# Embedding, relative-position attention and token-shift gated feed-forward over 128 sequences

A Trainium2 kernel in raw Bass, and a series of changes to it. Each change is traced through the code, then its result is given.

The kernel handles 128 sequences of 128 tokens as 32 groups of four. One call of `order` lists named steps over 41 slots, and `run` lets each engine execute the names in its own table. While one group is in attention, the feed-forward of the group before, the embedding and projections of the next and the row fetch of the one after are interleaved. Products go to eight PSUM banks, each with a full and an empty counter; banks 6 and 7 use `full_e`/`empty_e` and `full_m`/`empty_m`. Buffers such as `rows`, `mrows`, `normT`, `h2` and `xrk` (also `oav`) are reused, ordered by counters whose thresholds grow linearly with the group number.

## The inputs

The reference program's inputs, by name, type and shape:

~~~text
x: int32 [128, 128]
mask_BS_i1_0: int32 [128, 128]
L0_tok_word_emb: float32 [30522, 256]
L0_tok_pos_emb: float32 [128, 256]
L0_tok_type_emb: float32 [2, 256]
L0_tok_gamma: float32 [256]
L0_tok_beta: float32 [256]
L0_attn_Wq: float32 [256, 256]
L0_attn_Wk: float32 [256, 256]
L0_attn_Wv: float32 [256, 256]
L0_attn_Eq: float32 [129, 16]
L0_attn_Ek: float32 [129, 16]
L0_attn_Ev: float32 [129, 16]
L0_ffn_W_r: float32 [256, 256]
L0_ffn_W_k: float32 [256, 256]
L0_ffn_W_v: float32 [256, 256]
L0_ffn_mu_r: float32 [256]
L0_ffn_mu_k: float32 [256]
~~~

## The kernel

This version passes the check below.

~~~python
import concourse.bass as bass
from concourse import mybir
from contextlib import ExitStack
fp32 = mybir.dt.float32
bf16 = mybir.dt.bfloat16
i32 = mybir.dt.int32
ALU = mybir.AluOpType
ACT = mybir.ActivationFunctionType
P = 128
B, S, D = 128, 128, 256
H, HD = 16, 16
R = 64
GB = 4
NG = B // GB
TOK = GB * S
HB = H * GB
CT = D // P
NPART = 3
SLOTS = 6
TW = 2 * S - 1
VW = HD + 1
Q_PART = (0, 0, 0, 1, 1, 2)
K_PART = (0, 1, 2, 0, 1, 0)
KR = SLOTS * HD
KR1 = KR + NPART
RC = 8
NRC = S // RC
LAG = 4
RQ_ON_SCALAR = (3, 6, 9, 10, 11, 14)
SCALE = 1.0 / HD ** 0.5
LOWEST = -3.4028234e38
EPS_EMBED, EPS_NORM = 1e-12, 1e-5
def tower_kernel(nc, ids, types, word, pos, typ, gamma, beta, wq, wk, wv, eq, ek, ev,
                 wr_t, wk_t, wv_t, mu_r, mu_k, out):
    ctx = ExitStack()
    with ctx:
        def sb(name, shape, dt=fp32):
            return ctx.enter_context(nc.sbuf_tensor(name, shape, dt))
        def sem(name):
            return ctx.enter_context(nc.semaphore(name))
        rk = sb("rk", [P, HB * S])
        rq = sb("rq", [P, HB * S])
        qs = [sb(f"qs{i}", [P, HB * S], bf16) for i in range(2)]
        ks = [sb(f"ks{i}", [P, HB * S], bf16) for i in range(2)]
        vx = sb("vx", [P, GB * H * VW])
        h = [sb(f"h{i}", [P, GB * D]) for i in range(2)]
        h2 = sb("h2", [P, GB * D])
        rows = sb("rows", [P, GB * D])
        mrows = sb("mrows", [P, GB * D])
        normT = sb("normT", [P, CT * GB * (S + 1)])
        parts = sb("parts", [P, NPART * CT * TOK], bf16)
        pv = sb("pv", [P, TOK])
        ot = sb("ot", [P, HB * VW])
        orel = sb("orel", [P, HD * HB])
        xrk = sb("xrk", [P, 2 * CT * TOK])
        xr, xk = xrk[:, 0:CT * TOK], xrk[:, CT * TOK:]
        kact = xr
        oav = xrk
        avt = sb("avt", [P, S * HD])
        ekw = sb("ekw", [P, TW], bf16)
        eqw = sb("eqw", [P, TW], bf16)
        w_q, w_k, w_v, w_r, w_fk, w_fv = (sb(n, [P, CT * D]) for n in
                                          ("w_q", "w_k", "w_v", "w_r", "w_fk", "w_fv"))
        ident = sb("ident", [P, P])
        pos0 = sb("pos0", [P, D])
        dtype_ = sb("dtype_", [P, D])
        gam = sb("gam", [P, D])
        bet = sb("bet", [P, D])
        mur = sb("mur", [P, CT])
        muk = sb("muk", [P, CT])
        omur = sb("omur", [P, CT])
        omuk = sb("omuk", [P, CT])
        neghalf = sb("neghalf", [P, GB])
        idt = sb("idt", [P, GB], i32)
        tyt = sb("tyt", [P, GB], i32)
        tyf = sb("tyf", [P, GB])
        bn = [sb(f"bn{i}", [P, GB * 6]) for i in range(3)]
        mv = [sb(f"mv{i}", [P, GB * 2]) for i in range(3)]
        rstd = [sb(f"rstd{i}", [P, GB]) for i in range(3)]
        mx = sb("mx", [P, HB])
        rden = sb("rden", [P, HB])
        ekf = rk[0:HD, 0:TW]
        ekr = rk[0:HD, TW:2 * TW]
        eqf = rk[0:HD, 2 * TW:3 * TW]
        prod = rk[0:HD, 3 * TW:4 * TW]
        rest = rk[0:HD, 4 * TW:5 * TW]
        ones = rk[0:HD, 5 * TW:5 * TW + 1]
        pp = rk[0:1, 6 * TW:7 * TW]
        k_tab = qs[0][0:HD, 0:NPART * TW]
        q_tab = qs[1][0:HD, 0:NPART * TW]
        pp_tab = ks[0][0:1, 0:NPART * TW]
        ps = [ctx.enter_context(nc.psum_tensor(f"ps{i}", [P, 512], fp32)) for i in range(8)]
        ev_wide = nc.dram_tensor("ev_wide", [TW, HD], fp32, kind="Internal")
        q_dram = nc.dram_tensor("q_dram", [NPART, D, TOK], bf16, kind="Internal").ap()
        k_dram = nc.dram_tensor("k_dram", [NPART, D, TOK], bf16, kind="Internal").ap()
        o_dram = nc.dram_tensor("o_dram", [S, HD, HB], fp32, kind="Internal").ap()
        rk3 = rk[:, :].rearrange("p (n l) -> p n l", l=S)
        rq3 = rq[:, :].rearrange("p (n m) -> p n m", m=S)
        qs3 = [t[:, :].rearrange("p (n l) -> p n l", l=S) for t in qs]
        ks3 = [t[:, :].rearrange("p (n l) -> p n l", l=S) for t in ks]
        vx4 = vx[:, :].rearrange("p (b h c) -> p b h c", b=GB, c=VW)
        nT = normT[:, :].rearrange("p (n s) -> p n s", s=S + 1)
        parts3 = parts[:, :].rearrange("p (k t) -> p k t", k=NPART)
        ot3 = ot[:, :].rearrange("p (n c) -> p n c", c=VW)
        ot4 = ot[:, :].rearrange("p (b h c) -> p b h c", b=GB, c=VW)
        const_in = sem("const_in")
        setup_v = sem("setup_v")
        setup_g = sem("setup_g")
        pp_sum = sem("pp_sum")
        slots_in = sem("slots_in")
        wide_out = sem("wide_out")
        full = [sem(f"full{i}") for i in range(6)]
        empty = [sem(f"empty{i}") for i in range(6)]
        full_e = sem("full_e")
        empty_e = sem("empty_e")
        full_m = sem("full_m")
        empty_m = sem("empty_m")
        ids_in = sem("ids_in")
        words_in = sem("words_in")
        pos_added = sem("pos_added")
        tyf_ready = sem("tyf_ready")
        x_ready = sem("x_ready")
        stats = [sem(f"stats{i}") for i in range(3)]
        meanvar = [sem(f"meanvar{i}") for i in range(3)]
        eps_added = [sem(f"eps_added{i}") for i in range(3)]
        rstd_ready = [sem(f"rstd_ready{i}") for i in range(3)]
        normed = [sem(f"normed{i}") for i in range(3)]
        scaled = sem("scaled")
        h_ready = sem("h_ready")
        part0 = sem("part0")
        part1 = sem("part1")
        part2 = sem("part2")
        q_out = [sem(f"q_out{e}") for e in range(CT)]
        k_out = [sem(f"k_out{e}") for e in range(CT)]
        q_in = sem("q_in")
        k_in = sem("k_in")
        centred = sem("centred")
        exp_done = sem("exp_done")
        oav_out = sem("oav_out")
        orel_in = sem("orel_in")
        rden_ready = sem("rden_ready")
        o_sum = sem("o_sum")
        h2_ready = sem("h2_ready")
        o_norm = sem("o_norm")
        mixed = sem("mixed")
        squared = sem("squared")
        gated = sem("gated")
        result = sem("result")
        stored = sem("stored")
        passed = sem("passed")
        N_CONST = 16 * (6 + 5 + 2 + 2 + 1)
        N_SETUP_G = 5
        N_SETUP_V = 4 + 3 + 3 * 5 + 1 + 2 + 2 + 2
        EPS = (EPS_EMBED, EPS_NORM, EPS_NORM)
        USES = (12, 12, 17, 17, 9, 9)
        AV_BANK = (4, 5, 2, 3)
        EMBED_USES = ("t0", "t1", "q0", "q1", "k0", "k1", "v0", "v1")
        MIX_USES = ("t0", "t1", "r0", "r1", "k0", "k1", "v0", "v1")
        def n_rel(g, bank, c):
            return g * USES[bank] + c // 2
        def n_logit(g, u):
            return g * USES[2] + NRC // 2 + u // 2
        def n_probT(g, u):
            return g * USES[4] + u // 2
        def n_pv(g, q):
            return g * USES[0] + NRC // 2 + q
        def n_av(g, c):
            return (g + 1) * USES[AV_BANK[c]] - 1
        def n_embed(g, use):
            return g * len(EMBED_USES) + EMBED_USES.index(use)
        def n_mix(g, use):
            return g * len(MIX_USES) + MIX_USES.index(use)
        def rk_bank(c):
            return (0, 2)[c % 2]
        def rq_bank(c):
            return (1, 3)[c % 2]
        def past(g, n=1):
            return not isinstance(g, int) or g >= n
        def apart(eng):
            eng.sem_inc(passed, 1)
        MIX_AT = ((8, "combine"), (8, "residual"), (15, "stats2"), (15, "root2"), (16, "apply2"),
                  (16, "turn2", 0), (17, "turn2_out", 0), (17, "turn2", 1), (18, "turn2_out", 1),
                  (18, "mix_r"), (19, "mix_k"),
                  (19, "gate", 0), (20, "gate_out", 0), (21, "gate", 1), (22, "gate_out", 1),
                  (25, "key", 0), (26, "key_out", 0), (27, "square", 0), (28, "key", 1), (29, "key_out", 1),
                  (30, "square", 1),
                  (31, "value", 0), (32, "value_out", 0), (33, "value", 1), (34, "value_out", 1), (35, "store"))
        VALUES_AT = ((2, "v", 0), (4, "v_out", 0), (5, "v", 1), (7, "v_out", 1))
        EMBED_AT = ((4, "apply0"), (16, "gamma"), (17, "beta"), (18, "stats1"), (18, "root1"), (19, "apply1"),
                    (21, "turn1", 0), (22, "turn1_out", 0), (22, "turn1", 1), (23, "turn1_out", 1),
                    (23, "q", 0), (24, "q_out", 0), (25, "q_parts", 0), (24, "q", 1), (25, "q_out", 1), (26, "q_parts", 1),
                    (26, "k", 0), (27, "k_out", 0), (28, "k_parts", 0), (27, "k", 1), (28, "k_out", 1), (29, "k_parts", 1))
        ROWS_AT = ((28, "fetch"), (30, "gather", 0), (31, "gather", 1), (33, "gather", 2), (34, "gather", 3),
                   (36, "position"), (37, "type"), (39, "stats0"), (40, "root0"))
        STEPS_AT = dict(mix=MIX_AT, values=VALUES_AT, embed=EMBED_AT, rows=ROWS_AT)
        AHEAD = {x[1]: d for what, d in (("mix", -1), ("values", 0), ("embed", 1), ("rows", 2)) for x in STEPS_AT[what]}
        PRODUCTS = ("turn2", "gate", "key", "value", "turn1", "q", "k", "v")
        def order(*kinds):
            attend = "attend" in kinds
            steps = []
            for slot in range(NRC + H + LAG + 5):
                here = [tuple(x) for kind, steps_at in STEPS_AT.items() for at, *x in steps_at
                        if kind in kinds and at == slot]
                u = slot - NRC
                v, c = u - LAG, u - LAG - H
                if attend and u >= 0:
                    if u % 2 and 3 <= u < H + 3:
                        steps.append(("exp", (u - 3) // 2))
                    if 0 < u <= H:
                        steps.append(("centre", u - 1))
                    if 0 < v <= H:
                        steps.append(("prob_out", v - 1))
                    if v >= 5 and v % 4 == 1:
                        steps.append(("weigh_out", v // 4 - 1))
                    if v >= 6 and v % 4 == 2:
                        steps.append(("turn_out", v // 4 - 1))
                    if c > 0:
                        steps.append(("weigh_rel_out", c - 1))
                steps += [x for x in here if x[0] not in PRODUCTS]
                if attend:
                    if u < 0:
                        steps.append(("relative", slot))
                    elif u < H:
                        steps.append(("logits", u))
                    if 0 <= v < H:
                        steps.append(("probT", v))
                    if v >= 4 and v % 4 == 0 and v <= H:
                        steps.append(("weigh", v // 4 - 1))
                    if v >= 5 and v % 4 == 1:
                        steps.append(("turn", v // 4 - 1))
                    if 0 <= c < 4:
                        steps.append(("weigh_rel", c))
                steps += [x for x in here if x[0] in PRODUCTS]
            return steps
        def run(steps, table, g):
            for name, *arg in steps:
                if name in table:
                    d = AHEAD.get(name, 0)
                    table[name](g[0] + d, (g[1] + d) % 2, *arg)
        def pipeline(eng, table):
            everything = order("rows", "embed", "values", "attend", "mix")
            run(order("rows"), table, (-2, 0))
            run(order("rows", "embed"), table, (-1, 1))
            run(order("rows", "embed", "values", "attend"), table, (0, 0))
            with eng.Fori(0, NG // 2 - 2) as t:
                for i in (1, 2):
                    run(everything, table, (t * 2 + i, i % 2))
            run(everything, table, (NG - 3, 1))
            run(order("embed", "values", "attend", "mix"), table, (NG - 2, 0))
            run(order("values", "attend", "mix"), table, (NG - 1, 1))
            run(order("mix"), table, (NG, 0))
        block = ctx.enter_context(nc.Block())
        @block.sync
        def _(sp):
            def load(dst, src):
                sp.dma_start(dst, src).then_inc(const_in, 16)
            for dst, src in ((w_q, wq), (w_k, wk), (w_v, wv), (w_r, wr_t), (w_fk, wk_t), (w_fv, wv_t)):
                load(dst[:, :].rearrange("p (c n) -> p c n", c=CT), src.rearrange("(c p) n -> p c n", p=P))
            load(pos0[:, :], pos)
            load(gam[:, :], bass.AP(gamma.tensor, 0, [[0, P], [1, D]]))
            load(bet[:, :], bass.AP(beta.tensor, 0, [[0, P], [1, D]]))
            load(mur[:, :], mu_r)
            load(muk[:, :], mu_k)
            load(rows[:, 0:D], bass.AP(typ.tensor, 0, [[0, P], [1, D]]))
            load(rows[:, D:2 * D], bass.AP(typ.tensor, D, [[0, P], [1, D]]))
            load(ekf[:, R - 1:3 * R], ek)
            load(eqf[:, R - 1:3 * R], eq)
            wide = ev_wide.ap()
            sp.dma_start(wide[0:R - 1, :], bass.AP(ev.tensor, 0, [[0, R - 1], [1, HD]])).then_inc(wide_out, 16)
            sp.dma_start(wide[R - 1:3 * R, :], ev).then_inc(wide_out, 16)
            sp.dma_start(wide[3 * R:TW, :], bass.AP(ev.tensor, 2 * R * HD, [[0, R - 1], [1, HD]])).then_inc(wide_out, 16)
            sp.wait_ge(wide_out, 48)
            load(avt[:, :], bass.AP(ev_wide, 0, [[HD, P], [1, S * HD]]))
            sp.wait_ge(setup_v, N_SETUP_V)
            for s in range(SLOTS):
                sp.dma_start(ekw[s * HD:(s + 1) * HD, :], k_tab[:, K_PART[s] * TW:(K_PART[s] + 1) * TW]).then_inc(slots_in, 16)
                sp.dma_start(eqw[s * HD:(s + 1) * HD, :], q_tab[:, Q_PART[s] * TW:(Q_PART[s] + 1) * TW]).then_inc(slots_in, 16)
            for s in range(NPART):
                sp.dma_start(eqw[KR + s:KR + s + 1, :], pp_tab[:, s * TW:(s + 1) * TW]).then_inc(slots_in, 16)
            sp.wait_ge(slots_in, 16 * (2 * SLOTS + NPART))
            def fetch(g, par):
                if past(g):
                    sp.wait_ge(words_in, 16 * GB * g)
                if past(g):
                    sp.wait_ge(tyf_ready, g)
                    apart(sp)
                sp.dma_start(idt[:, :], ids[g]).then_inc(ids_in, 16)
                sp.dma_start(tyt[:, :], types[g]).then_inc(ids_in, 16)
            def parts_to_dram(g, e, dram, n_parts, out_done, in_done):
                if e == 0 and past(g):
                    sp.wait_ge(in_done, 16 * SLOTS * g)
                    apart(sp)
                sp.wait_ge(part2, n_parts)
                sp.dma_start(dram.rearrange("k (c p) t -> c p k t", p=P)[e],
                             parts3[:, :, e * TOK:(e + 1) * TOK]).then_inc(out_done[e], 16)
            def parts_to_slots(g, dram, slots, part_of, out_done, in_done):
                for e in range(CT):
                    sp.wait_ge(out_done[e], 16 * (g + 1))
                for s in range(SLOTS):
                    sp.dma_start(slots[s * HD:(s + 1) * HD, :].rearrange("p (n t) -> p n t", t=TOK),
                                 dram[part_of[s]].rearrange("(n d) t -> d n t", d=HD)).then_inc(in_done, 16)
            def q_parts(g, par, e):
                parts_to_dram(g, e, q_dram, 4 * g + e + 1, q_out, q_in)
                if e == 1:
                    parts_to_slots(g, q_dram, qs[par], Q_PART, q_out, q_in)
            def k_parts(g, par, e):
                parts_to_dram(g, e, k_dram, 4 * g + 2 + e + 1, k_out, k_in)
                if e == 1:
                    parts_to_slots(g, k_dram, ks[par], K_PART, k_out, k_in)
            def weigh_rel_out(g, par, c):
                if c == 0 and past(g):
                    sp.wait_ge(orel_in, 16 * g)
                    apart(sp)
                sp.wait_ge(empty[AV_BANK[c]], n_av(g, c) + 1)
                apart(sp)
                for j in range(4):
                    l = 32 * j + 8 * c
                    sp.dma_start(o_dram[l:l + 8].rearrange("l d n -> d l n"),
                                 oav[32 * j:32 * j + HD, 512 * c:512 * (c + 1)].rearrange("d (l n) -> d l n", n=HB)
                                 ).then_inc(oav_out, 16)
                if c == 3:
                    sp.wait_ge(oav_out, 256 * (g + 1))
                    if past(g):
                        sp.wait_ge(o_sum, g)
                        apart(sp)
                        sp.wait_ge(stored, 16 * g)
                        apart(sp)
                    sp.dma_start(orel[:, :], o_dram.rearrange("l d n -> l (d n)")).then_inc(orel_in, 16)
            def store(g, par):
                sp.wait_ge(result, 2 * (g + 1))
                apart(sp)
                sp.dma_start(out[g], h2[:, :].rearrange("p (b n) -> p b n", b=GB)).then_inc(stored, 16)
            pipeline(sp, dict(fetch=fetch, q_parts=q_parts, k_parts=k_parts, weigh_rel_out=weigh_rel_out, store=store))
            sp.wait_ge(stored, 16 * NG)
        @block.gpsimd
        def _(pool):
            gps = nc.gpsimd
            gps.memset(ident[:, :], 0.0).then_inc(setup_g, 1)
            pool.wait_ge(setup_g, 1)
            gps.affine_select(out=ident[:, :], in_=ident[:, :], compare_op=ALU.not_equal, fill=1.0, base=0,
                              pattern=[[-1, P]], channel_multiplier=1).then_inc(setup_g, 1)
            gps.memset(neghalf[:, :], -0.5).then_inc(setup_g, 1)
            gps.memset(normT[:, :], 0.0).then_inc(setup_g, 1)
            gps.memset(vx[:, :], 1.0).then_inc(setup_g, 1)
            pool.wait_ge(setup_g, N_SETUP_G)
            pool.wait_ge(const_in, N_CONST)
            pool.wait_ge(setup_v, N_SETUP_V)
            def inverse_root(kind, g):
                pool.wait_ge(meanvar[kind], GB * (g + 1))
                apart(pool)
                gps.tensor_scalar(rstd[kind][:, :], mv[kind][:, 1::2], EPS[kind], None, ALU.add).then_inc(eps_added[kind], 1)
                pool.wait_ge(eps_added[kind], g + 1)
                gps.tensor_tensor(rstd[kind][:, :], rstd[kind][:, :], neghalf[:, :], ALU.pow).then_inc(rstd_ready[kind], 1)
            rows3 = rows[:, :].rearrange("p (b n) -> p b n", b=GB)
            def gather(g, par, b):
                if b == 0:
                    pool.wait_ge(ids_in, 32 * (g + 1))
                    if past(g):
                        pool.wait_ge(part2, 4 * g)
                        apart(pool)
                gps.indirect_dma_start(rows[:, b * D:(b + 1) * D], None, word,
                                       bass.IndirectOffsetOnAxis(ap=idt[:, b:b + 1], axis=0)).then_inc(words_in, 16)
            def position(g, par):
                pool.wait_ge(words_in, 16 * GB * (g + 1))
                gps.tensor_tensor(rows3, rows3, pos0[:, :].unsqueeze(1).broadcast_to([P, GB, D]), ALU.add)\
                   .then_inc(pos_added, 1)
            def gamma_(g, par):
                pool.wait_ge(normed[0], GB * (g + 1))
                if past(g, 2):
                    pool.wait_ge(h2_ready, g - 1)
                h3 = h[par][:, :].rearrange("p (b n) -> p b n", b=GB)
                gps.tensor_tensor(h3, rows3, gam[:, :].unsqueeze(1).broadcast_to([P, GB, D]), ALU.mult).then_inc(scaled, 1)
            def beta_(g, par):
                pool.wait_ge(scaled, g + 1)
                h3 = h[par][:, :].rearrange("p (b n) -> p b n", b=GB)
                gps.tensor_tensor(h3, h3, bet[:, :].unsqueeze(1).broadcast_to([P, GB, D]), ALU.add).then_inc(h_ready, 1)
            def centre(g, par, u):
                pool.wait_ge(empty[2 + u % 2], n_logit(g, u) + 1)
                part = rq3[:, GB * u:GB * (u + 1), :]
                gps.tensor_tensor(part, part, mx[:, GB * u:GB * (u + 1)].unsqueeze(2).broadcast_to([P, GB, S]),
                                  ALU.subtract).then_inc(centred, 1)
            def residual(g, par):
                pool.wait_ge(o_norm, g + 1)
                gps.tensor_tensor(h2[:, :], h2[:, :], h[par][:, :], ALU.add).then_inc(h2_ready, 1)
            def square(g, par, e):
                pool.wait_ge(empty_m, n_mix(g, f"k{e}") + 1)
                t = kact[:, e * TOK:(e + 1) * TOK]
                gps.tensor_tensor(t, t, t, ALU.mult).then_inc(squared, 1)
            pipeline(pool, dict(gather=gather, position=position, root0=lambda g, par: inverse_root(0, g),
                                gamma=gamma_, beta=beta_, root1=lambda g, par: inverse_root(1, g), centre=centre,
                                residual=residual, root2=lambda g, par: inverse_root(2, g), square=square))
        @block.scalar
        def _(act):
            act.wait_ge(setup_g, N_SETUP_G)
            def copy(dst, src):
                return nc.scalar.activation(dst, src, ACT.Copy)
            def turned(c):
                return nT[:, c * GB:(c + 1) * GB, 1:S + 1]
            def turn1_out(g, par, c):
                act.wait_ge(full_e, n_embed(g, f"t{c}") + 1)
                if past(g, 2):
                    act.wait_ge(mixed, 2 * CT * (g - 1))
                copy(turned(c), ps[6][:, :].rearrange("p (b s) -> p b s", b=GB)).then_inc(empty_e, 1)
            def first_part(g, e, use, out_done, n_out):
                act.wait_ge(full_e, n_embed(g, use) + 1)
                if not isinstance(n_out, int) or n_out > 0:
                    act.wait_ge(out_done[e], n_out)
                copy(parts3[:, 0, e * TOK:(e + 1) * TOK], ps[6][:, :]).then_inc(part0, 1)
            def second_part(g, e, use):
                act.wait_ge(empty_e, n_embed(g, use) + 1)
                copy(parts3[:, 1, e * TOK:(e + 1) * TOK], rows[:, e * TOK:(e + 1) * TOK]).then_inc(part1, 1)
            def q_out_(g, par, e):
                first_part(g, e, f"q{e}", k_out, 16 * g)
            def q_parts(g, par, e):
                second_part(g, e, f"q{e}")
            def k_out_(g, par, e):
                first_part(g, e, f"k{e}", q_out, 16 * (g + 1))
            def k_parts(g, par, e):
                second_part(g, e, f"k{e}")
            def v_out(g, par, i):
                act.wait_ge(full_e, n_embed(g, f"v{i}") + 1)
                copy(vx4[:, 2 * i:2 * i + 2, :, 0:HD],
                     ps[6][:, :].rearrange("p (b h d) -> p b h d", b=2, d=HD)).then_inc(empty_e, 1)
            def relative(g, par, c):
                bank = rk_bank(c)
                act.wait_ge(full[bank], n_rel(g, bank, c) + 1)
                copy(rk3[:, :, RC * c:RC * (c + 1)],
                     ps[bank][:, :].rearrange("p (l n) -> p n l", n=HB)).then_inc(empty[bank], 1)
                if c in RQ_ON_SCALAR:
                    bank = rq_bank(c)
                    act.wait_ge(full[bank], n_rel(g, bank, c) + 1)
                    copy(rq3[:, :, RC * c:RC * (c + 1)],
                         ps[bank][:, :].rearrange("p (m n) -> p n m", n=HB)).then_inc(empty[bank], 1)
            def exp(g, par, n):
                act.wait_ge(centred, H * g + 2 * n + 2)
                part = rq3[:, GB * 2 * n:GB * (2 * n + 2), :]
                nc.scalar.activation(part, part, ACT.Exp, scale=SCALE).then_inc(exp_done, 1)
            def prob_out(g, par, u):
                bank = 4 + u % 2
                act.wait_ge(full[bank], n_probT(g, u) + 1)
                copy(rk[:, TOK * u:TOK * (u + 1)], ps[bank][:, :]).then_inc(empty[bank], 1)
            def weigh_out(g, par, q):
                act.wait_ge(full[0], n_pv(g, q) + 1)
                act.wait_ge(full[1], n_pv(g, q))
                copy(pv[:, :], ps[0][:, :]).then_inc(empty[0], 1)
            def weigh_rel_out(g, par, c):
                if c % 2 == 0:
                    bank = AV_BANK[c]
                    act.wait_ge(full[bank], n_av(g, c) + 1)
                    copy(oav[:, 512 * c:512 * (c + 1)], ps[bank][:, :]).then_inc(empty[bank], 1)
            def turn2_out(g, par, c):
                act.wait_ge(full_m, n_mix(g, f"t{c}") + 1)
                copy(turned(c), ps[7][:, :].rearrange("p (b s) -> p b s", b=GB))
                for dst, mu in ((xr, mur), (xk, muk)):
                    ins = nc.scalar.activation(dst[:, c * TOK:(c + 1) * TOK], ps[7][:, :], ACT.Copy, scale=mu[:, c:c + 1])
                ins.then_inc(empty_m, 1)
            def gate_out(g, par, i):
                act.wait_ge(full_m, n_mix(g, f"r{i}") + 1)
                nc.scalar.activation(mrows[:, TOK * i:TOK * (i + 1)], ps[7][:, :], ACT.Tanh,
                                     scale=0.5).then_inc(empty_m, 1)
            def key_out(g, par, e):
                act.wait_ge(full_m, n_mix(g, f"k{e}") + 1)
                nc.scalar.activation(kact[:, e * TOK:(e + 1) * TOK], ps[7][:, :], ACT.Relu).then_inc(empty_m, 1)
            pipeline(act, dict(turn1_out=turn1_out, q_out=q_out_, q_parts=q_parts, k_out=k_out_, k_parts=k_parts,
                               v_out=v_out, relative=relative, exp=exp, prob_out=prob_out, weigh_out=weigh_out,
                               weigh_rel_out=weigh_rel_out, turn2_out=turn2_out, gate_out=gate_out, key_out=key_out))
        @block.vector
        def _(dve):
            vec = nc.vector
            done = [0]
            def link(ins):
                done[0] += 1
                ins.then_inc(setup_v, 1)
                dve.wait_ge(setup_v, done[0])
            def split_table(tab, x, left, rows):
                for n in range(NPART):
                    part = tab[:, n * TW:(n + 1) * TW]
                    link(vec.tensor_copy(part, x))
                    if n < NPART - 1:
                        link(vec.tensor_tensor(left, x, part, ALU.subtract))
                    x = left
            dve.wait_ge(const_in, N_CONST)
            for t in (ekf, eqf):
                link(vec.tensor_copy(t[:, 0:R - 1], t[:, R - 1:R].broadcast_to([HD, R - 1])))
                link(vec.tensor_copy(t[:, 3 * R:TW], t[:, 3 * R - 1:3 * R].broadcast_to([HD, R - 1])))
            link(vec.tensor_copy(ekr, ekf[:, ::-1]))
            link(vec.memset(ones, 1.0))
            link(vec.tensor_tensor(prod, ekf, eqf, ALU.mult))
            split_table(k_tab, ekr, rest, HD)
            split_table(q_tab, eqf, rest, HD)
            dve.wait_ge(pp_sum, 1)
            link(vec.tensor_copy(pp, ps[7][0:1, 0:TW]))
            split_table(pp_tab, pp, rest[0:1, :], 1)
            link(vec.tensor_tensor(pos0[:, :], pos0[:, :], rows[:, 0:D], ALU.add))
            link(vec.tensor_tensor(dtype_[:, :], rows[:, D:2 * D], rows[:, 0:D], ALU.subtract))
            for one_less, mu in ((omur, mur), (omuk, muk)):
                link(vec.tensor_scalar(one_less[:, :], mu[:, :], -1.0, 1.0, ALU.mult, ALU.add))
            for i in range(2):
                link(vec.memset(ks[i][KR:KR1, :], 1.0))
            assert done[0] == N_SETUP_V
            dve.wait_ge(setup_g, N_SETUP_G)
            def statistics(kind, g, src):
                for b in range(GB):
                    vec.bn_stats(bn[kind][:, 6 * b:6 * b + 6], src[:, b * D:(b + 1) * D]).then_inc(stats[kind], 1)
                for b in range(GB):
                    dve.wait_ge(stats[kind], GB * g + b + 1)
                    apart(dve)
                    vec.bn_aggr(mv[kind][:, 2 * b:2 * b + 2], bn[kind][:, 6 * b:6 * b + 6]).then_inc(meanvar[kind], 1)
            def normalise(kind, g, src, dst):
                dve.wait_ge(rstd_ready[kind], g + 1)
                for b in range(GB):
                    vec.tensor_scalar(dst[:, b * D:(b + 1) * D], src[:, b * D:(b + 1) * D],
                                      mv[kind][:, 2 * b:2 * b + 1], rstd[kind][:, b:b + 1],
                                      ALU.subtract, ALU.mult).then_inc(normed[kind], 1)
            def type_(g, par):
                dve.wait_ge(ids_in, 32 * (g + 1))
                vec.tensor_copy(tyf[:, :], tyt[:, :]).then_inc(tyf_ready, 1)
                dve.wait_ge(tyf_ready, g + 1)
                dve.wait_ge(pos_added, g + 1)
                for b in range(GB):
                    row = rows[:, b * D:(b + 1) * D]
                    vec.scalar_tensor_tensor(row, dtype_[:, :], tyf[:, b:b + 1], row, ALU.mult, ALU.add)\
                       .then_inc(x_ready, 1)
            def stats0(g, par):
                dve.wait_ge(x_ready, GB * (g + 1))
                statistics(0, g, rows)
            def apply0(g, par):
                normalise(0, g, rows, rows)
            def stats1(g, par):
                dve.wait_ge(h_ready, g + 1)
                statistics(1, g, h[par])
            def apply1(g, par):
                normalise(1, g, h[par], rows)
            def left_over(g, e, n, use):
                dve.wait_ge(part0, 4 * g + 2 * n + e + 1)
                if n:
                    dve.wait_ge(part2, 4 * g + e + 1)
                vec.tensor_tensor(rows[:, e * TOK:(e + 1) * TOK], ps[6][:, :],
                                  parts3[:, 0, e * TOK:(e + 1) * TOK], ALU.subtract).then_inc(empty_e, 1)
            def last_part(g, e, n):
                dve.wait_ge(part1, 4 * g + 2 * n + e + 1)
                vec.tensor_tensor(parts3[:, 2, e * TOK:(e + 1) * TOK], rows[:, e * TOK:(e + 1) * TOK],
                                  parts3[:, 1, e * TOK:(e + 1) * TOK], ALU.subtract).then_inc(part2, 1)
            def q_out_(g, par, e):
                left_over(g, e, 0, f"q{e}")
            def q_parts(g, par, e):
                last_part(g, e, 0)
            def k_out_(g, par, e):
                left_over(g, e, 1, f"k{e}")
            def k_parts(g, par, e):
                last_part(g, e, 1)
            def relative(g, par, c):
                if c not in RQ_ON_SCALAR:
                    bank = rq_bank(c)
                    dve.wait_ge(full[bank], n_rel(g, bank, c) + 1)
                    vec.tensor_copy(rq3[:, :, RC * c:RC * (c + 1)],
                                    ps[bank][:, :].rearrange("p (m n) -> p n m", n=HB)).then_inc(empty[bank], 1)
            def logits(g, par, u):
                bank = 2 + u % 2
                if u == 0:
                    for n in (1, 3):
                        dve.wait_ge(empty[n], n_rel(g, n, NRC))
                dve.wait_ge(full[bank], n_logit(g, u) + 1)
                apart(dve)
                for b in range(GB):
                    n = GB * u + b
                    ins = vec.tensor_tensor_reduce(out=rq3[:, n, :], in0=ps[bank][:, b * S:(b + 1) * S],
                                                   in1=rq3[:, n, :], scale=1.0, scalar=LOWEST, op0=ALU.add,
                                                   op1=ALU.max, accum_out=mx[:, n:n + 1])
                ins.then_inc(empty[bank], 1)
            def turn_out(g, par, q):
                dve.wait_ge(full[1], n_pv(g, q) + 1)
                if q == 0 and past(g):
                    dve.wait_ge(o_sum, g)
                vec.tensor_copy(ot4[:, :, 4 * q:4 * q + 4, :],
                                ps[1][:, :].rearrange("p (b j c) -> p b j c", b=GB, j=4)[:, :, :, 0:VW])\
                   .then_inc(empty[1], 1)
            def weigh_rel_out(g, par, c):
                if c % 2:
                    bank = AV_BANK[c]
                    dve.wait_ge(full[bank], n_av(g, c) + 1)
                    vec.tensor_copy(oav[:, 512 * c:512 * (c + 1)], ps[bank][:, :]).then_inc(empty[bank], 1)
            def combine(g, par):
                dve.wait_ge(empty[1], USES[1] * (g + 1))
                vec.reciprocal(rden[:, :], ot3[:, :, HD]).then_inc(rden_ready, 1)
                dve.wait_ge(orel_in, 16 * (g + 1))
                vec.tensor_tensor(h2[:, :].rearrange("p (b h d) -> p b h d", b=GB, d=HD), ot4[:, :, :, 0:HD],
                                  orel[:, :].rearrange("p (d h b) -> p b h d", d=HD, b=GB), ALU.add)\
                   .then_inc(o_sum, 1)
                dve.wait_ge(o_sum, g + 1)
                dve.wait_ge(rden_ready, g + 1)
                n3 = h2[:, :].rearrange("p (n d) -> p n d", d=HD)
                vec.tensor_tensor(n3, n3, rden[:, :].unsqueeze(2).broadcast_to([P, HB, HD]), ALU.mult)\
                   .then_inc(o_norm, 1)
            def stats2(g, par):
                dve.wait_ge(h2_ready, g + 1)
                statistics(2, g, h2)
            def apply2(g, par):
                normalise(2, g, h2, mrows)
            def mix_rows(g, dst, one_less):
                for c in range(CT):
                    dve.wait_ge(empty_m, n_mix(g, f"t{c}") + 1)
                    row = dst[:, c * TOK:(c + 1) * TOK].rearrange("p (b s) -> p b s", b=GB)
                    vec.scalar_tensor_tensor(row, nT[:, c * GB:(c + 1) * GB, 0:S], one_less[:, c:c + 1], row,
                                             ALU.mult, ALU.add).then_inc(mixed, 1)
            def mix_r(g, par):
                mix_rows(g, xr, omur)
            def mix_k(g, par):
                mix_rows(g, xk, omuk)
            def value_out(g, par, i):
                half = slice(TOK * i, TOK * (i + 1))
                dve.wait_ge(empty_m, n_mix(g, "r1") + 1)
                dve.wait_ge(full_m, n_mix(g, f"v{i}") + 1)
                vec.scalar_tensor_tensor(mrows[:, half], mrows[:, half], 1.0, ps[7][:, :], ALU.add, ALU.mult)\
                   .then_inc(empty_m, 1)
                dve.wait_ge(empty_m, n_mix(g, f"v{i}") + 1)
                vec.scalar_tensor_tensor(h2[:, half], mrows[:, half], 0.5, h2[:, half], ALU.mult, ALU.add)\
                   .then_inc(result, 1)
            pipeline(dve, dict(type=type_, stats0=stats0, apply0=apply0, stats1=stats1, apply1=apply1, q_out=q_out_, q_parts=q_parts,
                               k_out=k_out_, k_parts=k_parts, relative=relative, logits=logits, turn_out=turn_out,
                               weigh_rel_out=weigh_rel_out, combine=combine, stats2=stats2, apply2=apply2,
                               mix_r=mix_r, mix_k=mix_k, value_out=value_out))
        @block.tensor
        def _(pe):
            mm = nc.tensor.matmul
            pe.wait_ge(const_in, N_CONST)
            pe.wait_ge(setup_v, 4 + 3)
            mm(ps[7][0:1, 0:TW], ones, prod, start=True, stop=True).then_inc(pp_sum, 1)
            pe.wait_ge(setup_g, N_SETUP_G)
            pe.wait_ge(slots_in, 16 * (2 * SLOTS + NPART))
            def transpose(dst, src, **kw):
                return mm(dst, src, ident[:, :], is_transpose=True, **kw)
            def features(dst, src, c):
                for b in range(GB):
                    ins = transpose(dst[:, b * S:(b + 1) * S], src[:, b * D + c * P:b * D + (c + 1) * P],
                                    start=True, stop=True)
                return ins
            def tile_product(dst, w, e, src):
                for c in range(CT):
                    ins = mm(dst[:, :], w[:, c * D + e * P:c * D + (e + 1) * P], src(c), start=c == 0, stop=c == CT - 1)
                return ins
            def row_product(dst, w, i, src):
                for n in range(2):
                    for c in range(CT):
                        ins = mm(dst[:, n * D:(n + 1) * D], src(c, 2 * i + n), w[:, c * D:(c + 1) * D],
                                 start=c == 0, stop=c == CT - 1)
                return ins
            def turn1(g, par, c):
                pe.wait_ge(normed[1], GB * (g + 1))
                if past(g) or c:
                    pe.wait_ge(empty_e, n_embed(g, f"t{c}"))
                features(ps[6], rows, c).then_inc(full_e, 1)
            def project(g, w, e, use):
                pe.wait_ge(empty_e, n_embed(g, use))
                tile_product(ps[6], w, e, lambda c: nT[:, c * GB:(c + 1) * GB, 1:S + 1]).then_inc(full_e, 1)
            def q(g, par, e):
                project(g, w_q, e, f"q{e}")
            def k(g, par, e):
                project(g, w_k, e, f"k{e}")
            def v(g, par, i):
                pe.wait_ge(empty_e, n_embed(g, f"v{i}"))
                row_product(ps[6], w_v, i, lambda c, b: nT[:, c * GB + b, 1:S + 1]).then_inc(full_e, 1)
            def relative(g, par, c):
                if c == 0:
                    pe.wait_ge(q_in, 16 * SLOTS * (g + 1))
                    pe.wait_ge(k_in, 16 * SLOTS * (g + 1))
                bank = rk_bank(c)
                if past(g) or c > 1:
                    pe.wait_ge(empty[bank], n_rel(g, bank, c))
                for i in range(RC):
                    l = RC * c + i
                    ins = mm(ps[bank][:, i * HB:(i + 1) * HB], ekw[0:KR, S - 1 - l:TW - l], qs3[par][0:KR, :, l],
                             start=True, stop=True)
                ins.then_inc(full[bank], 1)
                bank = rq_bank(c)
                if past(g) or c > 1:
                    pe.wait_ge(empty[bank], n_rel(g, bank, c))
                for i in range(RC):
                    m = RC * c + i
                    ins = mm(ps[bank][:, i * HB:(i + 1) * HB], eqw[0:KR1, S - 1 - m:TW - m], ks3[par][0:KR1, :, m],
                             start=True, stop=True)
                ins.then_inc(full[bank], 1)
            def logits(g, par, u):
                bank = 2 + u % 2
                if u == 0:
                    for n in (0, 2):
                        pe.wait_ge(empty[n], n_rel(g, n, NRC))
                pe.wait_ge(empty[bank], n_logit(g, u))
                for b in range(GB):
                    n = GB * u + b
                    dst = ps[bank][:, b * S:(b + 1) * S]
                    mm(dst, qs3[par][0:KR, n, :], ks3[par][0:KR, n, :], start=True, stop=False)
                    ins = transpose(dst, rk3[:, n, :], start=False, stop=True)
                ins.then_inc(full[bank], 1)
            def probT(g, par, u):
                bank = 4 + u % 2
                pe.wait_ge(exp_done, H // 2 * g + u // 2 + 1)
                if past(g) or u > 1:
                    pe.wait_ge(empty[bank], n_probT(g, u))
                for b in range(GB):
                    ins = transpose(ps[bank][:, b * S:(b + 1) * S], rq3[:, GB * u + b, :], start=True, stop=True)
                ins.then_inc(full[bank], 1)
            def weigh(g, par, q):
                for n in (4, 5):
                    pe.wait_ge(empty[n], n_probT(g, 4 * q + 4))
                pe.wait_ge(empty[0], n_pv(g, q))
                if q == 0:
                    pe.wait_ge(empty_e, n_embed(g, "v1") + 1)
                for b in range(GB):
                    for j in range(4):
                        hd = 4 * q + j
                        ins = mm(ps[0][32 * j:32 * j + VW, b * S:(b + 1) * S], vx4[:, b, hd, :],
                                 rk3[:, GB * hd + b, :], start=True, stop=True, tile_position=(0, 32 * j))
                ins.then_inc(full[0], 1)
            def turn(g, par, q):
                pe.wait_ge(empty[0], n_pv(g, q) + 1)
                pe.wait_ge(empty[1], n_pv(g, q))
                for b in range(GB):
                    ins = transpose(ps[1][:, b * P:(b + 1) * P], pv[:, b * S:(b + 1) * S], start=True, stop=True)
                ins.then_inc(full[1], 1)
            def weigh_rel(g, par, c):
                bank = AV_BANK[c]
                pe.wait_ge(empty[bank], n_av(g, c))
                for i in range(8):
                    for j in range(4):
                        l = 32 * j + 8 * c + i
                        ins = mm(ps[bank][32 * j:32 * j + HD, i * HB:(i + 1) * HB], avt[:, (S - 1 - l) * HD:(S - l) * HD],
                                 rk3[:, :, l], start=True, stop=True, tile_position=(0, 32 * j))
                ins.then_inc(full[bank], 1)
            def turn2(g, par, c):
                pe.wait_ge(normed[2], GB * (g + 1))
                if isinstance(g, int) or c:
                    pe.wait_ge(empty_m, n_mix(g, f"t{c}"))
                features(ps[7], mrows, c).then_inc(full_m, 1)
            def gate(g, par, i):
                pe.wait_ge(mixed, 2 * CT * g + CT)
                pe.wait_ge(empty_m, n_mix(g, f"r{i}"))
                row_product(ps[7], w_r, i, lambda c, b: xr[:, c * TOK + b * S:c * TOK + (b + 1) * S])\
                    .then_inc(full_m, 1)
            def key(g, par, e):
                pe.wait_ge(mixed, 2 * CT * (g + 1))
                pe.wait_ge(empty_m, n_mix(g, f"k{e}"))
                tile_product(ps[7], w_fk, e, lambda c: xk[:, c * TOK:(c + 1) * TOK]).then_inc(full_m, 1)
            def value(g, par, i):
                pe.wait_ge(squared, CT * (g + 1))
                pe.wait_ge(empty_m, n_mix(g, f"v{i}"))
                row_product(ps[7], w_fv, i, lambda c, b: kact[:, c * TOK + b * S:c * TOK + (b + 1) * S])\
                    .then_inc(full_m, 1)
            pipeline(pe, dict(turn1=turn1, q=q, k=k, v=v, relative=relative, logits=logits, probT=probT,
                              weigh=weigh, turn=turn, weigh_rel=weigh_rel, turn2=turn2, gate=gate, key=key,
                              value=value))
_INS = ['ids', 'types', 'word', 'pos', 'typ', 'gamma', 'beta', 'wq', 'wk', 'wv', 'eq', 'ek', 'ev',
        'wr_t', 'wk_t', 'wv_t', 'mu_r', 'mu_k']
def kernel(**inputs):
    import numpy as np
    import concourse.bacc as bacc
    from concourse.bass_utils import run_bass_kernel_spmd
    x = {k: np.asarray(v) for k, v in inputs.items()}
    def by_group(a):
        return a.reshape(NG, GB, S).transpose(0, 2, 1)
    data = dict(
        ids=by_group(x['x']), types=by_group(x['mask_BS_i1_0']), word=x['L0_tok_word_emb'],
        pos=x['L0_tok_pos_emb'], typ=x['L0_tok_type_emb'], gamma=x['L0_tok_gamma'], beta=x['L0_tok_beta'],
        wq=x['L0_attn_Wq'], wk=x['L0_attn_Wk'], wv=x['L0_attn_Wv'], eq=x['L0_attn_Eq'].T, ek=x['L0_attn_Ek'].T,
        ev=x['L0_attn_Ev'][::-1], wr_t=x['L0_ffn_W_r'].T, wk_t=x['L0_ffn_W_k'].T, wv_t=x['L0_ffn_W_v'].T,
        mu_r=x['L0_ffn_mu_r'].reshape(CT, P).T, mu_k=x['L0_ffn_mu_k'].reshape(CT, P).T)
    nc = bacc.Bacc("TRN2", target_bir_lowering=False, num_devices=1, dynamic_dma_scratch_size=8192)
    arrays, args = {}, []
    for name in _INS:
        a = np.ascontiguousarray(data[name])
        arrays[f"in_{name}"] = a
        args.append(nc.dram_tensor(f"in_{name}", a.shape, mybir.dt.from_np(a.dtype), kind="ExternalInput").ap())
    out = nc.dram_tensor("out", (B, S, D), fp32, kind="ExternalOutput").ap()
    tower_kernel(nc, *args, out.rearrange("(g b) s n -> g s b n", b=GB))
    r = run_bass_kernel_spmd(nc, [arrays], core_ids=[0])
    return r.results[0]["out"]
~~~

## The check

Each version is built for the chip and then run in the instruction-level simulator with its race detector on. The run must end, and the outputs must be finite and agree with the reference within bounds. A version can fail by a data race (a PSUM bank conflict among them), a semaphore race, a deadlock, NaN or inf, wrong values, a read of memory that it has not written, or a refusal by the build. The simulator fills memory that was never written with NaN and refuses most reads of bytes that still belong to an earlier tile.

## Change 1, to the kernel above

~~~diff
--- before.py
+++ after.py
@@ -68,8 +68,6 @@
         bet = sb("bet", [P, D])
         mur = sb("mur", [P, CT])
         muk = sb("muk", [P, CT])
-        omur = sb("omur", [P, CT])
-        omuk = sb("omuk", [P, CT])
         neghalf = sb("neghalf", [P, GB])
         idt = sb("idt", [P, GB], i32)
         tyt = sb("tyt", [P, GB], i32)
@@ -142,6 +140,7 @@
         o_sum = sem("o_sum")
         h2_ready = sem("h2_ready")
         o_norm = sem("o_norm")
+        diff_ready = sem("diff_ready")
         mixed = sem("mixed")
         squared = sem("squared")
         gated = sem("gated")
@@ -150,7 +149,7 @@
         passed = sem("passed")
         N_CONST = 16 * (6 + 5 + 2 + 2 + 1)
         N_SETUP_G = 5
-        N_SETUP_V = 4 + 3 + 3 * 5 + 1 + 2 + 2 + 2
+        N_SETUP_V = 4 + 3 + 3 * 5 + 1 + 2 + 2
         EPS = (EPS_EMBED, EPS_NORM, EPS_NORM)
         USES = (12, 12, 17, 17, 9, 9)
         AV_BANK = (4, 5, 2, 3)
@@ -178,10 +177,10 @@
             return not isinstance(g, int) or g >= n
         def apart(eng):
             eng.sem_inc(passed, 1)
-        MIX_AT = ((8, "combine"), (8, "residual"), (15, "stats2"), (15, "root2"), (16, "apply2"),
+        MIX_AT = ((9, "combine"), (9, "residual"), (15, "stats2"), (16, "root2"), (16, "apply2"),
                   (16, "turn2", 0), (17, "turn2_out", 0), (17, "turn2", 1), (18, "turn2_out", 1),
-                  (18, "mix_r"), (19, "mix_k"),
-                  (19, "gate", 0), (20, "gate_out", 0), (21, "gate", 1), (22, "gate_out", 1),
+                  (18, "diff"), (19, "mix_r"), (20, "mix_k"),
+                  (20, "gate", 0), (21, "gate_out", 0), (22, "gate", 1), (23, "gate_out", 1),
                   (25, "key", 0), (26, "key_out", 0), (27, "square", 0), (28, "key", 1), (29, "key_out", 1),
                   (30, "square", 1),
                   (31, "value", 0), (32, "value_out", 0), (33, "value", 1), (34, "value_out", 1), (35, "store"))
@@ -450,11 +449,9 @@
                     copy(oav[:, 512 * c:512 * (c + 1)], ps[bank][:, :]).then_inc(empty[bank], 1)
             def turn2_out(g, par, c):
                 act.wait_ge(full_m, n_mix(g, f"t{c}") + 1)
-                copy(turned(c), ps[7][:, :].rearrange("p (b s) -> p b s", b=GB))
-                for dst, mu in ((xr, mur), (xk, muk)):
-                    ins = nc.scalar.activation(dst[:, c * TOK:(c + 1) * TOK], ps[7][:, :], ACT.Copy, scale=mu[:, c:c + 1])
-                ins.then_inc(empty_m, 1)
+                copy(turned(c), ps[7][:, :].rearrange("p (b s) -> p b s", b=GB)).then_inc(empty_m, 1)
             def gate_out(g, par, i):
+                act.wait_ge(mixed, 2 * CT * (g + 1))
                 act.wait_ge(full_m, n_mix(g, f"r{i}") + 1)
                 nc.scalar.activation(mrows[:, TOK * i:TOK * (i + 1)], ps[7][:, :], ACT.Tanh,
                                      scale=0.5).then_inc(empty_m, 1)
@@ -493,8 +490,6 @@
             split_table(pp_tab, pp, rest[0:1, :], 1)
             link(vec.tensor_tensor(pos0[:, :], pos0[:, :], rows[:, 0:D], ALU.add))
             link(vec.tensor_tensor(dtype_[:, :], rows[:, D:2 * D], rows[:, 0:D], ALU.subtract))
-            for one_less, mu in ((omur, mur), (omuk, muk)):
-                link(vec.tensor_scalar(one_less[:, :], mu[:, :], -1.0, 1.0, ALU.mult, ALU.add))
             for i in range(2):
                 link(vec.memset(ks[i][KR:KR1, :], 1.0))
             assert done[0] == N_SETUP_V
@@ -521,7 +516,6 @@
                     row = rows[:, b * D:(b + 1) * D]
                     vec.scalar_tensor_tensor(row, dtype_[:, :], tyf[:, b:b + 1], row, ALU.mult, ALU.add)\
                        .then_inc(x_ready, 1)
-            def stats0(g, par):
                 dve.wait_ge(x_ready, GB * (g + 1))
                 statistics(0, g, rows)
             def apply0(g, par):
@@ -597,16 +591,21 @@
                 statistics(2, g, h2)
             def apply2(g, par):
                 normalise(2, g, h2, mrows)
-            def mix_rows(g, dst, one_less):
+            def diff(g, par):
+                dve.wait_ge(empty_m, n_mix(g, "t1") + 1)
+                vec.tensor_tensor(mrows[:, :].rearrange("p (n s) -> p n s", s=S), nT[:, :, 1:S + 1], nT[:, :, 0:S],
+                                  ALU.subtract).then_inc(diff_ready, 1)
+            def mix_rows(g, dst, mu):
+                dve.wait_ge(diff_ready, g + 1)
                 for c in range(CT):
-                    dve.wait_ge(empty_m, n_mix(g, f"t{c}") + 1)
-                    row = dst[:, c * TOK:(c + 1) * TOK].rearrange("p (b s) -> p b s", b=GB)
-                    vec.scalar_tensor_tensor(row, nT[:, c * GB:(c + 1) * GB, 0:S], one_less[:, c:c + 1], row,
-                                             ALU.mult, ALU.add).then_inc(mixed, 1)
+                    vec.scalar_tensor_tensor(
+                        dst[:, c * TOK:(c + 1) * TOK].rearrange("p (b s) -> p b s", b=GB),
+                        mrows[:, c * TOK:(c + 1) * TOK].rearrange("p (b s) -> p b s", b=GB), mu[:, c:c + 1],
+                        nT[:, c * GB:(c + 1) * GB, 0:S], ALU.mult, ALU.add).then_inc(mixed, 1)
             def mix_r(g, par):
-                mix_rows(g, xr, omur)
+                mix_rows(g, xr, mur)
             def mix_k(g, par):
-                mix_rows(g, xk, omuk)
+                mix_rows(g, xk, muk)
             def value_out(g, par, i):
                 half = slice(TOK * i, TOK * (i + 1))
                 dve.wait_ge(empty_m, n_mix(g, "r1") + 1)
@@ -616,9 +615,9 @@
                 dve.wait_ge(empty_m, n_mix(g, f"v{i}") + 1)
                 vec.scalar_tensor_tensor(h2[:, half], mrows[:, half], 0.5, h2[:, half], ALU.mult, ALU.add)\
                    .then_inc(result, 1)
-            pipeline(dve, dict(type=type_, stats0=stats0, apply0=apply0, stats1=stats1, apply1=apply1, q_out=q_out_, q_parts=q_parts,
+            pipeline(dve, dict(type=type_, apply0=apply0, stats1=stats1, apply1=apply1, q_out=q_out_, q_parts=q_parts,
                                k_out=k_out_, k_parts=k_parts, relative=relative, logits=logits, turn_out=turn_out,
-                               weigh_rel_out=weigh_rel_out, combine=combine, stats2=stats2, apply2=apply2,
+                               weigh_rel_out=weigh_rel_out, combine=combine, stats2=stats2, apply2=apply2, diff=diff,
                                mix_r=mix_r, mix_k=mix_k, value_out=value_out))
         @block.tensor
         def _(pe):
~~~

The change has turn2_out fill only normT, adds a diff step that writes adjacent-column differences into mrows for mix_rows to scale and add, folds stats0 into type_, and shifts several mix slots. Two things are to be checked: whether mrows keeps the differences until both mixes have read them before gate_out overwrites it, and whether the vector engine writes xr and xk only after the DMAs reading oav finish.

apply2 fills mrows and turn2 on TensorE reads it. diff opens with `dve.wait_ge(empty_m, n_mix(g, "t1") + 1)`, which is 8g+2. That count needs both turn2_out copies, each of which waits for its transposes on full_m, so the old mrows has been read and normT is filled. mix_rows waits for diff_ready g+1, one increment per group, and each call adds 2 to mixed. gate_out waits for `2 * CT * (g + 1)`, that is 4(g+1), so both mixes have read mrows before Tanh overwrites it. mix_k, in slot 20, waits for nothing the gate produces.

weigh_rel_out issues 4 × 4 DMAs from oav, 256 counts per group, and Sync waits for `256 * (g + 1)` before loading orel. combine, Vector slot 9, waits for orel_in 16(g+1). mix_r and mix_k follow in slots 19 and 20 of the same in-order queue, so xr and xk are written after those DMAs finish.

The setup links now number 4+3+15+1+2+2 = 27, equal to `N_SETUP_V`. type_ itself issues the four bn_aggr that root0 counts; `if name in table` skips stats0.

Verdict: it passes the check.

Result: the version passed the check.

## Change 2, on top of change 1

~~~diff
--- before.py
+++ after.py
@@ -185,12 +185,12 @@
                   (30, "square", 1),
                   (31, "value", 0), (32, "value_out", 0), (33, "value", 1), (34, "value_out", 1), (35, "store"))
         VALUES_AT = ((2, "v", 0), (4, "v_out", 0), (5, "v", 1), (7, "v_out", 1))
-        EMBED_AT = ((4, "apply0"), (16, "gamma"), (17, "beta"), (18, "stats1"), (18, "root1"), (19, "apply1"),
+        EMBED_AT = ((4, "apply0"), (10, "gamma"), (16, "beta"), (17, "stats1"), (18, "root1"), (19, "apply1"),
                     (21, "turn1", 0), (22, "turn1_out", 0), (22, "turn1", 1), (23, "turn1_out", 1),
                     (23, "q", 0), (24, "q_out", 0), (25, "q_parts", 0), (24, "q", 1), (25, "q_out", 1), (26, "q_parts", 1),
                     (26, "k", 0), (27, "k_out", 0), (28, "k_parts", 0), (27, "k", 1), (28, "k_out", 1), (29, "k_parts", 1))
-        ROWS_AT = ((28, "fetch"), (30, "gather", 0), (31, "gather", 1), (33, "gather", 2), (34, "gather", 3),
-                   (36, "position"), (37, "type"), (39, "stats0"), (40, "root0"))
+        ROWS_AT = ((28, "fetch"), (30, "gather", 0), (32, "gather", 1), (33, "gather", 2), (34, "gather", 3),
+                   (36, "position"), (38, "type"), (40, "root0"))
         STEPS_AT = dict(mix=MIX_AT, values=VALUES_AT, embed=EMBED_AT, rows=ROWS_AT)
         AHEAD = {x[1]: d for what, d in (("mix", -1), ("values", 0), ("embed", 1), ("rows", 2)) for x in STEPS_AT[what]}
         PRODUCTS = ("turn2", "gate", "key", "value", "turn1", "q", "k", "v")
~~~

The change moves gamma to slot 10, beta to 16, stats1 to 17, gather 1 to 32 and type to 38, and drops the stats0 entry from ROWS_AT. Two things are to be checked: whether gamma_ writes h[par] only after residual has read its earlier contents, and whether each engine's new step order still lets type_ supply every meanvar[0] increment that root0 awaits.

While group i is in attention, residual runs for group i-1 and gamma_ for group i+1, and both name h[(i+1) % 2]. residual stands in slot 9 of GpSimd's list and adds 1 to h2_ready per group, which brings the count to i. gamma_ stands in slot 10, and `pool.wait_ge(h2_ready, g - 1)` asks for i. The write follows the completed read, and the increment it needs lies ahead of it in the same queue. residual waits only for o_norm from combine in Vector slot 9, and apply0 in slot 4 supplies normed[0].

type_ ends in `statistics(0, g, rows)`, which adds four to meanvar[0] per call. Vector's table holds no stats0 key, so dropping that entry removes no work. The gathers in slots 30, 32, 33 and 34 give words_in 64 per group. position in slot 36 waits for them, type in slot 38 waits for pos_added, and root0 in slot 40 asks for 4(g+1). type_ runs once for each group 0 to 31.

beta, stats1, root1 and apply1 in slots 16 to 19 keep their order through scaled, h_ready, meanvar[1] and rstd_ready[1].

Verdict: it passes the check.

Result: the version passed the check.

## Change 3, to the kernel above

~~~diff
--- before.py
+++ after.py
@@ -178,10 +178,10 @@
             return not isinstance(g, int) or g >= n
         def apart(eng):
             eng.sem_inc(passed, 1)
-        MIX_AT = ((8, "combine"), (8, "residual"), (15, "stats2"), (15, "root2"), (16, "apply2"),
+        MIX_AT = ((9, "combine"), (9, "residual"), (15, "stats2"), (16, "root2"), (16, "apply2"),
                   (16, "turn2", 0), (17, "turn2_out", 0), (17, "turn2", 1), (18, "turn2_out", 1),
-                  (18, "mix_r"), (19, "mix_k"),
-                  (19, "gate", 0), (20, "gate_out", 0), (21, "gate", 1), (22, "gate_out", 1),
+                  (18, "diff"), (19, "mix_r"), (20, "mix_k"),
+                  (20, "gate", 0), (21, "gate_out", 0), (22, "gate", 1), (23, "gate_out", 1),
                   (25, "key", 0), (26, "key_out", 0), (27, "square", 0), (28, "key", 1), (29, "key_out", 1),
                   (30, "square", 1),
                   (31, "value", 0), (32, "value_out", 0), (33, "value", 1), (34, "value_out", 1), (35, "store"))
~~~

The change edits only MIX_AT, moving combine, residual, root2, mix_r, mix_k and the gate steps to later slots and listing a diff step at slot 18. Two things are to be checked: whether run handles the name diff correctly on every engine given the tables passed to pipeline, and whether the full_m, empty_m and mixed waits can all be met in the new order.

run calls a step only under `if name in table`. The five dictionaries passed to pipeline have no key diff, and its AHEAD entry of -1 is looked up only inside that branch. order lists the name in slot 18, and every engine steps over it without emitting an instruction. turn2_out still writes the scaled xr and xk that mix_rows adds to.

TensorE adds 8 to full_m per group, and empty_m receives 8 from two each of turn2_out, gate_out, key_out and value_out. turn2_out in slots 17 and 18 brings empty_m to 8g+2. mix_r in slot 19 and mix_k in slot 20 wait for 8g+1 and 8g+2. gate 0 in slot 20 needs mixed 4g+2 from mix_r; gate_out 0 in slot 21 needs full_m 8g+3. gate 1 in slot 22 needs empty_m 8g+3, gate_out 1 in slot 23 raises it to 8g+4, and key in slot 25 needs that and mixed 4(g+1).

Upstream, combine and residual share slot 9, stats2 is in slot 15, and root2 and apply2 are in slot 16. root2's four meanvar[2] counts come from slot 15. Each wait has its producer queued ahead.

Verdict: it passes the check.

Result: the version passed the check.

## Change 4, on top of change 2

~~~diff
--- before.py
+++ after.py
@@ -26,7 +26,7 @@
 RC = 8
 NRC = S // RC
 LAG = 4
-RQ_ON_SCALAR = (3, 6, 9, 10, 11, 14)
+RQ_ON_SCALAR = (1, 4, 7, 10, 11, 12, 15)
 SCALE = 1.0 / HD ** 0.5
 LOWEST = -3.4028234e38
 EPS_EMBED, EPS_NORM = 1e-12, 1e-5
@@ -68,6 +68,8 @@
         bet = sb("bet", [P, D])
         mur = sb("mur", [P, CT])
         muk = sb("muk", [P, CT])
+        omur = sb("omur", [P, CT])
+        omuk = sb("omuk", [P, CT])
         neghalf = sb("neghalf", [P, GB])
         idt = sb("idt", [P, GB], i32)
         tyt = sb("tyt", [P, GB], i32)
~~~

The change assigns a different set of seven rq chunks to the scalar engine through RQ_ON_SCALAR and allocates omur and omuk in SBUF. Two things are to be checked: whether each rq chunk is copied by exactly one engine with one empty[bank] increment per bank use, and whether the empty[1] and empty[3] waits in logits cover every scalar-engine write to rq, the last chunk included.

ScalarE's relative copies an rq chunk under `if c in RQ_ON_SCALAR:` and Vector's under `if c not in RQ_ON_SCALAR:`, so the sixteen chunks split without overlap. rq_bank sends even chunks to bank 1 and odd ones to bank 3. Bank 1 gets 4, 10 and 12 from ScalarE and 0, 2, 6, 8 and 14 from Vector. Bank 3 gets 1, 7, 11 and 15 from ScalarE and 3, 5, 9 and 13 from Vector. Each copy carries one `.then_inc(empty[bank], 1)`, eight per bank. TensorE waits for `n_rel(g, bank, c)` before refilling a bank, so the copies of one bank are serialised across both engines.

Vector's logits waits, at u == 0, for empty[1] ≥ 12g+8 and empty[3] ≥ 17g+8. Each count includes all eight copies of its bank, chunk 15 by ScalarE among those of bank 3, before rq3 is read. Later increments on these banks come from turn_out, logits and weigh_rel_out, behind that wait on Vector.

Each copy also waits for full[bank]. The Trainium skill's PSUM page states that matmuls complete in program order, so the preceding group's probT reads of rq are over. omur and omuk are named by no instruction.

Verdict: it passes the check.

Result: the version passed the check.
